# A change to a kernel

A Trainium2 kernel in raw Bass. Each change is traced through the code before it is run; then its result is given, and at the end why.

## The kernel

This version passes the check below. Parts that the changes do not touch are left out, as marked.

~~~python
from contextlib import ExitStack
import numpy as np
import concourse.bass as bass
from concourse import mybir
F32 = mybir.dt.float32
F32R = mybir.dt.float32r
I32 = mybir.dt.int32
U8 = mybir.dt.uint8
BF16 = mybir.dt.bfloat16
ALU = mybir.AluOpType
ACT = mybir.ActivationFunctionType
AX = mybir.AxisListType.X
P = 128
NB = 8
S = 512
NT = 4
D = 256
H = 16
DH = 64
NN = NB * NT
EPS = 1e-5
# ... lines 22 to 24 left out
E8, M = 8, 128
NS_E = 2 * NN + E8
# ... lines 27 to 32 stand in the diff
    matmul = transpose = activation = tensor_tensor = tensor_scalar = tensor_copy = tensor_reduce = op
    tensor_tensor_reduce = scalar_tensor_tensor = reciprocal = bn_stats = bn_aggr = memset = affine_select = op
    dma_start = indirect_dma_start = then_inc = drain = op
# ... lines 36 to 41 left out
        self.idle, self.over, self.count, self.landed = {True: [], False: []}, set(), {}, []
# ... lines 43 to 52 left out
    def did(self, name, *key):
        step = 16 if name[:2] in ("d_", "i_") else 1
        if not self.real:
            if name not in self.sem:
                self.begin(name)
            assert name not in self.over, name
            i = self.sem[name][0]
            self.count[i] += step
            assert key not in self.value[name], (name, key)
            self.value[name][key] = self.count[i]
        return self.sem[name][1], step
# ... lines 64 to 73 left out
    def wait_ge(self, *conds):
        if not self.c.real:
            return
        want = {}
        flat = list(conds)
        while flat:
            x = flat.pop(0)
            if isinstance(x, list):
                flat = x + flat
            elif x is not None:
                i, sem = self.c.sem[x[0]]
                v = self.c.value[x[0]][x[1:]]
                if v > max(self.seen.get(i, 0), want.get(i, (0, 0))[0]):
                    want[i] = (v, sem)
        for i, (v, sem) in want.items():
            self.e.wait_ge(sem, v)
            self.seen[i] = v
class Cell:
    def __init__(self, ap, *over):
        self.ap, self.over = ap, list(over)
class Use:
    def __init__(self, i, cell):
        self.i, self.ap, self.room = i, cell.ap, cell.over
class Ring:
    def __init__(self, cells):
        self.cells = [c if isinstance(c, Cell) else Cell(c) for c in cells]
        self.n, self.taken = 0, {}
    def take(self, key, *over):
        if key not in self.taken:
            i = self.n % len(self.cells)
            self.n += 1
            self.taken[key] = Use(i, self.cells[i])
            self.cells[i].over = list(over)
        return self.taken[key]
    def of(self, key):
        return self.taken[key] if key in self.taken else Use(0, self.cells[0])
class Arena:
    def __init__(self, nc, start, end):
        self.nc, self.start, self.pos, self.end = nc, start, start, end
    def __call__(self, name, shape, dt=F32):
        size = int(np.prod(shape[1:])) * mybir.dt.size(dt)
        at = (self.pos + 31) // 32 * 32
        self.pos = at + size
        assert self.pos <= self.end, (name, self.pos, self.end)
        return self.nc.alloc_sbuf_tensor_at(name, list(shape), dt, offset=at)
# ... lines 119 to 127 left out
def at(name, *key):
    return (name, *key)
# ... lines 130 to 154 left out
def cols(t):
    return t[tuple(slice(None) for _ in t.shape)]
# ... lines 157 to 204 left out
def last_heads():
# ... lines 206 to 208 left out
    one = list(weave((head_middle(b, 0), 11), (head_middle(b, 1), 11), (head_front(b, 2), 2))) + list(head_front(b, 3))
# ... lines 210 to 215 stand in the diff
    half = H // 2
    last = NB * half
    def step(m):
# ... lines 219 to 222 left out
        turn = lambda *lots: [("turn_p", o[0], 2 * o[1] + j, lot) for j, lot in lots] if old else []
# ... lines 224 to 230 left out
        end = done and d[1] == half - 1
# ... lines 232 to 260 left out
    sb, top = Arena(nc, k.base, k.split), Arena(nc, k.split, k.hi)
# ... lines 262 to 310 left out
    k.ob.cells[0].over = [at("nvwo_mm", 0)]
    k.zt = top("zt", [P, D])
# ... lines 313 to 316 left out
        cell.over = [at("wn1", 0), at("wn1", 1)]
    for step, *key in k.order1 + k.tail1:
        if step in ("hs", "hv"):
# ... lines 320 to 327 left out
def ln_tiles(sb, tag, n):
    return [dict(st=sb(f"{tag}st{i}", [P, NT, 6]), mv=sb(f"{tag}mv{i}", [P, NT, 2]),
                 ve=sb(f"{tag}ve{i}", [P, NT]), rs=sb(f"{tag}rs{i}", [P, NT])) for i in range(n)]
def sync_one(k, sp, w):
    ins, did = k.ins, k.c.did
# ... lines 333 to 359 left out
def sync_one_steps(k, sp, w, order):
    ins, did = k.ins, k.c.did
    xv = ins["x"].rearrange("b (t p) d -> b p t d", p=P)
    for step, *key in order:
        if step == "keys":
            b = key[0]
            if b + 1 < NB:
                w.wait_ge(at("turn_x", b, 0), at("turn_x", b, 1))
                sp.dma_start(cols(k.xin), xv[b + 1]).then_inc(*did("d_xin", b + 1))
# ... lines 369 to 374 stand in the diff
        elif step == "turn_o" and key[0] < NB - 1:
# ... lines 376 to 378 left out
            sp.dma_start(x.ap[:, :], ins["x"][b, t * P:(t + 1) * P, :]).then_inc(*did(f"d_xr{t % 2}", b, t))
        elif step == "x1":
            b, t = key
            w.wait_ge(at("x1", b, t))
            sp.dma_start(k.x1d[b * NT + t], x1_tile(k, b, t)).then_inc(*did(f"d_x1_{t % 2}", b, t))
def tensor_one(k, pe, w, order):
    did, ident = k.c.did, k.ident
# ... lines 386 to 443 left out
                          start=False, stop=True, tile_position=(DH * j, 0)).then_inc(*did("S", b, p, t, j))
# ... lines 445 to 540 left out
    did = k.c.did
# ... lines 542 to 591 left out
                dv.tensor_tensor_reduce(pb.ap[:, j, SEG[t]:SEG[t] + n], rS.of(("S", b, p, t, j)).ap[:, 0:n],
                                        k.bias[:, h, CAUSAL[t]:CAUSAL[t + 1]], -1.0, sn.ap[:, t, h:h + 1], ALU.add, ALU.min,
                                        ms.ap[:, 0, j, t:t + 1]).then_inc(*did("ttr", b, p, t, j))
# ... lines 595 to 626 left out
                dv.tensor_scalar(k.hn[:, 2 * u + j, :], k.acc[u][:, j * D:(j + 1) * D], n["mv"][:, j, 0:1], n["rs"][:, j:j + 1],
                                 ALU.subtract, ALU.mult).then_inc(*did("norm_o", b, 2 * u + j))
# ... lines 629 to 633 left out
        elif step in ("hs", "hv"):
# ... lines 635 to 666 left out
def ln_stats(k, dv, w, tag, key, n, srcs):
    did = k.c.did
    for i, s in enumerate(srcs):
        dv.bn_stats(n["st"][:, i, :], s).then_inc(*did(tag + "_st", *key, i))
    for i in range(len(srcs)):
        w.wait_ge(at(tag + "_st", *key, i))
        dv.bn_aggr(n["mv"][:, i, :], n["st"][:, i, :]).then_inc(*did(tag + "_ag", *key, i))
    w.wait_ge(at(tag + "_ag", *key, len(srcs) - 1))
    dv.tensor_scalar(n["ve"][:, 0:len(srcs)], n["mv"][:, 0:len(srcs), 1], EPS, None, ALU.add).then_inc(*did(tag + "_ve", *key))
# ... lines 676 to 686 left out
        one, two = q3[:, 4 * u:4 * u + 4, :].unsqueeze(2).broadcast_to([P, 4, H, 16]), k3.unsqueeze(1).broadcast_to([P, 4, H, 16])
# ... lines 688 to 691 left out
        one, two = s3[:, 4 * u:4 * u + 4, :].unsqueeze(2).broadcast_to([P, 4, 16, H]), v3.unsqueeze(1).broadcast_to([P, 4, 16, H])
# ... lines 693 to 711 left out
    did = k.c.did
# ... lines 713 to 813 left out
    did = k.c.did
# ... lines 815 to 825 left out
            po.tensor_tensor(n["rs"][:, 0:NT], n["ve"][:, 0:NT], k.mhalf[:, 0:NT], ALU.pow).then_inc(*did("lnx_rs", *key))
            w.wait_ge(at("minus", 0))
            po.tensor_tensor(k.nmr[:, :], n["mv"][:, :, 0], k.minus[:, :], ALU.mult).then_inc(*did("lnx_ne", *key))
            w.wait_ge(at("lnx_rs", *key), at("lnx_ne", *key))
            po.tensor_tensor(k.nmr[:, :], k.nmr[:, :], n["rs"][:, 0:NT], ALU.mult).then_inc(*did("lnx_nm", *key))
# ... lines 831 to 833 left out
            po.tensor_tensor(n["rs"][:, 0:2], n["ve"][:, 0:2], k.mhalf[:, 0:2], ALU.pow).then_inc(*did("lno_rs", *key))
        elif step == "clear" and key[0] == 0:
            po.memset(k.zt[:, :], 0.0).then_inc(*did("zero", 0))
        elif step in ("hs", "hv"):
# ... lines 838 to 851 left out
GT = GB * NT
LOT = ((0, 3 * NT), (3 * NT, NN - NT), (NN - NT, NN))
# ... lines 854 to 858 left out
SENT = (1, 1, 2, 1, 2, 2, 1, 2, 0, 2, 1)
def order_tail():
    start, one, two, end = last_heads()
    turns = [("r_init",)] + [(x, b) for b in range(NB - 1) for x in ("r_turn", "r_score", "r_back")]
    rows = [[("scatter", n) for n in range(*lots)] for lots in LOT]
    early = rows[0] + rows[1]
# ... lines 865 to 875 left out
    for n, part in enumerate(two):
# ... lines 877 to 881 left out
        early = early[SENT[n]:]
    out += chain
    for part in end:
        out += part + [next(share)] + early[:2]
        early = early[2:]
    out += early
    b = NB - 1
    out += [("r_turn", b), ("r_score", b), ("r_back", b)] + routes(LAST)[:-1] + [next(share), ("count", LAST)]
# ... lines 890 to 896 stand in the diff
    k.exc, k.inc = [None] * len(LOT), [None] * len(LOT)
    k.order2 = order_two(share)
    k.yd = nc.dram_tensor("y_scratch", [NN, P, D], F32).ap()
    k.yed = nc.dram_tensor("ye_scratch", [NS_E * P, D], F32).ap()
    k.wt = sb("ew_wt", [P, 2, E8])
    k.wg = sb("ew_wg", [DH, E8])
# ... lines 903 to 908 stand in the diff
    k.upper = sb("ew_upper", [P, P])
    k.thr = sb("ew_thr", [P, 2 * NN])
    k.iota = sb("ew_iota", [P, NS_E])
# ... lines 912 to 924 left out
    k.tot = sb("e_tot", [P, 4, E8])
# ... lines 926 to 936 left out
    k.kk = Ring([low(f"e_kk{i}", [P, 2, 2, M]) for i in range(3)])
    k.aS = Ring([low(f"e_aS{i}", [P, 2, P]) for i in range(3)])
    k.eys = Ring([low(f"e_ys{i}", [P, 2, D]) for i in range(3)])
    k.bank = [Cell(k.ps[:, i, :]) for i in range(8)]
# ... lines 941 to 945 left out
    at_ = Arena(nc, k.base, k.base + 17 * 1024)
# ... lines 947 to 953 left out
    k.mb1 = at_("mw_b1", [P, D])
    k.mx = at_("m_x", [P, NT, D])
# ... lines 956 to 960 left out
def sync_two(k, sp, w, order):
    did, ins = k.c.did, k.ins
    def load(name, i, dst, src):
        sp.dma_start(dst, src).then_inc(*did("d_" + name, i))
    for step, *key in order:
        if step == "e_weights":
# ... lines 967 to 974 left out
            load("shared", 1, cols(k.su), ins["sh_up"].rearrange("(c p) m -> p c m", p=P))
            load("shared", 2, cols(k.sd), ins["sh_down"].rearrange("(c p) m -> p c m", p=P))
            load("tables", 0, cols(k.upper), ins["c_upper"])
# ... lines 978 to 983 stand in the diff
            load("mw", 7, cols(k.mwv), ins["wi_v"].rearrange("(c p) n -> p c n", p=P))
            load("mw", 1, cols(k.mbqk), ins["bi_qk"])
            load("mw", 2, cols(k.mbv), row(ins["bi"][2 * D:3 * D]))
# ... lines 987 to 992 left out
        elif step == "e_load":
            for x in range(E8):
                g4 = k.gu[:, x, :].rearrange("p (c k m) -> p c k m", c=2, k=2)
                sp.dma_start(g4[:, :, 0, :], ins["moe_gate"][x].rearrange("(c p) m -> p c m", p=P)).then_inc(*did("d_gu", 2 * x))
                sp.dma_start(g4[:, :, 1, :], ins["moe_up"][x].rearrange("(c p) m -> p c m", p=P)).then_inc(*did("d_gu", 2 * x + 1))
                sp.dma_start(k.dn[:, x, :], ins["moe_down"][x]).then_inc(*did("d_dn", x))
        elif step == "shared":
            i = key[0]
            if i >= 3 and i % 2 == 1:
# ... lines 1002 to 1007 stand in the diff
                y = k.eys.of(j - 3)
                w.wait_ge(at("e_yc", j - 3))
                sp.dma_start(k.yed[pairs_of(j - 3), :].rearrange("(u p) d -> p u d", p=P), y.ap[:, :, :]).then_inc(*did(f"d_eys{(j - 3) % 3}", j - 3))
def tensor_two(k, pe, w, order):
    did, ident = k.c.did, k.ident
# ... lines 1013 to 1119 left out
def vector_two(k, dv, w, order):
    did = k.c.did
    for step, *key in order:
# ... lines 1123 to 1129 left out
        elif step in ("r_soft", "r_rank", "r_cnt", "r_oh"):
# ... lines 1131 to 1153 left out
        elif step == "count":
# ... lines 1155 to 1160 stand in the diff
            i = key[0] - 1
# ... lines 1162 to 1182 left out
def wide8(t, n):
    return t.unsqueeze(1).broadcast_to([P, n, E8])
def count(k, dv, w, g):
    did = k.c.did
    n0, n1 = LOT[g]
# ... lines 1188 to 1199 left out
    inc, exc, row = c[a], c[1 - a], c[2]
# ... lines 1201 to 1223 left out
def slots(k, dv, w):
    did = k.c.did
    n = 2 * NN
    tot, nt, first, base = [k.tot[:, i, :] for i in range(4)]
# ... lines 1228 to 1240 left out
    te, own, at_ = [k.tev[:, i, :] for i in range(3)]
# ... lines 1242 to 1260 left out
    did = k.c.did
    n0, n1 = LOT[g]
    n, row = 2 * (n1 - n0), k.cum[g][2]
# ... lines 1264 to 1272 left out
def route(k, dv, w, step, g):
    did = k.c.did
    n0, n1 = LOT[g]
    GT = n1 - n0
# ... lines 1277 to 1293 left out
        own = lv.unsqueeze(3).broadcast_to([P, GT, E8, E8])
# ... lines 1295 to 1300 left out
        prior = k.before[:, :, :].unsqueeze(1).broadcast_to([P, GT, E8, E8])
# ... lines 1302 to 1312 left out
    did = k.c.did
# ... lines 1314 to 1363 left out
    did = k.c.did
# ... lines 1365 to 1384 left out
G4 = 4
# ... lines 1386 to 1391 left out
def period(b):
# ... lines 1393 to 1430 left out
    if b == NB - 3:
        load = [x for e in range(E8) for x in (("g_w1", e), ("g_w2", e))] + [("g_b1",)]
# ... lines 1433 to 1456 left out
def order_three():
    first = lambda b: [x for part in fetch_steps(b).values() for x in part]
# ... lines 1459 to 1465 left out
def setup_three(k, nc, ins):
    sb = Arena(nc, k.end2, k.hi)
# ... lines 1468 to 1471 left out
    at_y = (sb.pos + 31) // 32 * 32
    k.yT = sb("m_yT", [P, 2, S])
    k.myg = Ring([sb(f"m_yg{i}", [P, D]) for i in range(4)])
    at_q = sb.pos
    k.q2 = Ring([sb(f"m_q{i}", [P, S]) for i in range(12)])
    at_k = sb.pos
    k.k2 = Ring([sb(f"m_k{i}", [P, S]) for i in range(12)])
    for i in range(12):
        k.k2.cells[i].over = [at("m_k0", i)]
    at_v = sb.pos
    k.va = Ring([sb(f"m_va{i}", [P, NT, H, 32]) for i in range(3)])
    for i in range(3):
        k.va.cells[i].over = [at("m_va1", i)]
    k.mmx = Ring([sb(f"m_mx{i}", [P, NT, P]) for i in range(3)])
    for i in range(3):
        k.mmx.cells[i].over = [at("m_mx0", i)]
    at_p = sb.pos
    k.pt = Ring([sb(f"m_pt{i}", [P, G4, S]) for i in range(2)])
    k.of = sb("m_of", [P, S])
# ... lines 1491 to 1495 left out
    end = (sb.pos + 31) // 32 * 32
# ... lines 1497 to 1499 left out
    done = [at("m_exp", NB - 1, G4 - 1, NT - 1, j) for j in range(2)]
# ... lines 1501 to 1510 stand in the diff
    return dict(st=n["st"][:, t:t + 1, :], mv=n["mv"][:, t:t + 1, :], ve=n["ve"][:, t:t + 1], rs=n["rs"][:, t:t + 1])
# ... lines 1512 to 1514 left out
    did, ins = k.c.did, k.ins
# ... lines 1516 to 1548 left out
def tensor_three(k, pe, w, order):
    did, ident = k.c.did, k.ident
    for step, *key in order:
# ... lines 1552 to 1575 left out
        elif step == "m_max":
            b, g, t, half = key
            ring, q, kk = score_ring(k, b), k.q2.of((b, g)), k.k2.of((b, g))
# ... lines 1579 to 1653 left out
def vector_three(k, dv, w, order):
    did = k.c.did
    for step, *key in order:
# ... lines 1657 to 1670 left out
                dv.scalar_tensor_tensor(k.mx[:, t, :], y.ap[:, :], k.egate[:, n:n + 1], k.mx[:, t, :], ALU.mult, ALU.add).then_inc(*did("m_ga", b, t, u))
# ... lines 1672 to 1709 left out
        elif step == "f_norm":
            b, t = key
            z, n = k.zb[t].of((b, t)), tile_norm(k, t)
# ... lines 1713 to 1719 stand in the diff
def scalar_three(k, ac, w, order):
    did, ins = k.c.did, k.ins
    for step, *key in order:
        if step == "m_init":
            w.wait_ge(at("d_mw", 6))
            for i in range(12):
                ac.activation(k.k2.cells[i].ap[:, :], k.mbqk[:, G4 + 1:G4 + 2].broadcast_to([P, S]), ACT.Copy).then_inc(*did("m_k0", i))
# ... lines 1727 to 1732 left out
        elif step == "p_qk":
# ... lines 1734 to 1736 left out
            ac.activation(u.ap[:, :], one_bank(prep_ring(k, b).of(("qk", b, g)).ap), ACT.Identity, bias=k.mbq[:, g:g + 1],
                          scale=k.mbqk[:, G4:G4 + 1]).then_inc(*did("m_qkc", b, g))
# ... lines 1739 to 1754 left out
def gpsimd_three(k, po, w, order):
    did = k.c.did
    for step, *key in order:
# ... lines 1758 to 1774 left out
        elif step == "f_out":
# ... lines 1776 to 1778 left out
            po.tensor_tensor(n["rs"][:, 0:1], n["ve"][:, 0:1], k.mhalf[:, 0:1], ALU.pow).then_inc(*did("lnm_rs", b, t))
        elif step == "f_norm" and key[0] < NB - 1:
            b, t = key
            z = k.zb[t].of((b, t))
            w.wait_ge(at("m_xn", b, t))
# ... lines 1784 to 1815 stand in the diff
    k.cw = e["mx"]("h_cw", [P, NN, E8])
    k.hoh = e["mx"]("h_oh", [P, NN, E8])
# ... lines 1818 to 1831 stand in the diff
    k.hupper = e["end"]("hw_upper", [P, P])
    k.hthr = e["end"]("hw_thr", [P, NN])
# ... lines 1834 to 1858 stand in the diff
        sp.dma_start(dst, src).then_inc(*did("d_" + name, i))
    for step, *key in order:
        if step == "h_tables":
# ... lines 1862 to 1867 left out
            load("htab", 0, cols(k.hbefore), ins["c_before"])
            load("htab", 1, cols(k.hupper), ins["c_upper"])
            load("htab", 2, cols(k.hthr), ins["c_thr"][:, 0:NN])
# ... lines 1871 to 1900 stand in the diff
        if step == "h_turn":
            b = key[0]
            for c in range(2):
                m = k.hA.take(("turn", b, c), at("h_xT", b, c))
                w.wait_ge(at(f"d_hx2{b}", 0) if b < NB - 2 else at("m_lb" if b < NB - 1 else "m_lv", b, NT - 1), m.room)
# ... lines 1906 to 1908 left out
        elif step == "h_score":
            b = key[0]
# ... lines 1911 to 1917 stand in the diff
            l = k.hlgT.of(b)
            g = hlot(b)
            if b * NT == HLOT[g][0]:
# ... lines 1921 to 1927 left out
        elif step == "h_count":
# ... lines 1929 to 1932 left out
            w.wait_ge(at("h_oh", g), at("d_htab", 4), at("h_ones", 0), m.room)
            pe.matmul(m.ap[:, 0:n], k.hupper[:, :], flat, start=True, stop=True).then_inc(*did("hc_mm", g, 0))
            pe.matmul(m.ap[:, 256:256 + n], k.hones[:, :], flat, start=True, stop=True).then_inc(*did("hc_mm", g, 1))
        elif step == "h_expert":
            j = key[0]
# ... lines 1938 to 1946 stand in the diff
            if 0 <= j - 1 < NS_H:
# ... lines 1948 to 1956 left out
            if 0 <= j - 3 < NS_H:
# ... lines 1958 to 1963 left out
                i.then_inc(*did("h_o", n))
            if 0 <= j - 2 < NS_H:
                n = j - 2
                q, m = k.hhb.of(n), k.hT4.take(("e", n), at("h_relu", n))
                w.wait_ge(at("h_hb", n), m.room)
# ... lines 1969 to 1981 stand in the diff
        if step == "h_tables":
# ... lines 1983 to 1985 left out
        elif step == "h_count":
# ... lines 1987 to 1994 stand in the diff
                n = j - 1
                w.wait_ge(at("h_tei", 0))
                k.hreg_v[n] = dv.value_load(k.htei[0:1, n:n + 1], min_val=0, max_val=E8 - 1)
                q = k.hhb.take(n, at("h_hT_t", n))
                w.wait_ge(at("h_h", n), at("d_hw", E8, 0), q.room)
# ... lines 2000 to 2036 stand in the diff
# ... lines 2037 to 2044 left out
    inc, exc, row_ = c[a], c[1 - a], c[2]
# ... lines 2046 to 2065 left out
    dv.tensor_copy(k.hsposi[:, n0:n1], k.hspos[:, n0:n1]).then_inc(*did("hc_pos", g))
    k.exch[g], k.inch[g] = exc, inc
def hslots(k, dv, w):
    did = k.c.did
    tot, nt, first, base = [k.htot[:, i, :] for i in range(HLAST, HLAST + 4)]
    n = HLOT[HLAST][1] - HLOT[HLAST][0]
    w.wait_ge(at("hc_more", HLAST))
    dv.tensor_tensor(tot, k.htot[:, HLAST - 1, :], k.inch[HLAST][:, n - 1, :], ALU.add).then_inc(*did("hs_tot", 0))
    w.wait_ge(at("hs_tot", 0))
    dv.tensor_tensor(k.hmore[:, :, :], tot.unsqueeze(2).broadcast_to([P, E8, NN]),
                     k.hthr[:, :].unsqueeze(1).broadcast_to([P, E8, NN]), ALU.is_gt).then_inc(*did("hs_tot", 1))
    w.wait_ge(at("hs_tot", 1))
    dv.tensor_reduce(nt, k.hmore[:, :, :], AX, ALU.add).then_inc(*did("hs_tot", 2))
    w.wait_ge(at("hs_tot", 2))
    dv.tensor_tensor(k.hmore[:, :, 0:E8], k.hbefore[:, :, :], wide8(nt, E8), ALU.mult).then_inc(*did("hs_tot", 3))
# ... lines 2081 to 2118 stand in the diff
    G, X, n = 4, 2, n1 - n0
    l, s_, wv = k.hlg[:, n0:n1, :], k.hsm[:, :, n0:n1, :], k.cw[:, n0:n1, :]
# ... lines 2121 to 2125 left out
    w.wait_ge(at("m_AV", NB - 2, G4 - 1, NT - 1), at("m_mT", NB - 1, G4 - 1))
# ... lines 2127 to 2168 left out
    dv.tensor_tensor(pairs[:, :, :, 1], quad(7), pairs[:, :, :, 0], ALU.subtract).then_inc(*did("hg_out", g))
def scalar_four(k, ac, w, order):
    did, ins = k.c.did, k.ins
    for step, *key in order:
        if step == "h_turn":
            b = key[0]
            xt = k.hxT.take(b, at("h_lg", b))
# ... lines 2176 to 2182 stand in the diff
            w.wait_ge(at("h_lg", b), at("m_mT", NB - 1, G4 - 1), l.room)
            ac.activation(l.ap[:, :], k.hA.of(("score", b)).ap[0:12, :], ACT.Identity, bias=k.bgx[:, 0:1]).then_inc(*did("h_lgT", b))
# ... lines 2185 to 2189 left out
        elif step == "h_expert":
            j = key[0]
            if j < NS_H:
                t = k.hsT.take(j, at("h_h", j))
                w.wait_ge(at("h_sT_t", j), t.room)
                ac.activation(t.ap[:, :, :], k.hX.of(("e", j)).ap[:, 0:D].rearrange("p (c k) -> p c k", c=2), ACT.Copy).then_inc(*did("h_sT", j))
            if 0 <= j - 2 < NS_H:
                n = j - 2
# ... lines 2198 to 2237 stand in the diff
        self.nc, self.ins, self.out = nc, ins, out
        self.c = Counts(nc, ctx)
        self.fence = ctx.enter_context(nc.semaphore("fence"))
# ... lines 2241 to 2246 stand in the diff
        self.ident = sb("ident", [P, P])
        self.mhalf = sb("mhalf", [P, NT])
        self.epos = sb("e_pos2", [P, 2 * NN], I32)
        self.egate = sb("e_gate2", [P, 2 * NN])
        self.base = sb.pos
        self.ereg, self.hreg, self.hreg_v = {}, {}, {}
# ... lines 2253 to 2256 left out
def row(v):
    return v.rearrange("(o n) -> o n", o=1).broadcast_to([P, v.shape[0]])
# ... lines 2259 to 2355 left out
    before = np.tril(np.ones((8, 8), np.float32), -1)
# ... lines 2357 to 2373 left out
    rows = np.stack([np.where(place < 16, 0.25, 1.0), place == 16], 1).astype(np.float32)
# ... lines 2375 to 2401 left out
    ins = {k: nc.dram_tensor("in_" + k, v.shape, mybir.dt.from_np(v.dtype), kind="ExternalInput").ap()
           for k, v in arrays.items()}
    out = nc.dram_tensor("out_y", (NB, S, D), F32, kind="ExternalOutput").ap()
# ... lines 2405 to 2407 left out
~~~

## The check

Each version is built for the chip and then run in the instruction-level simulator with its race detector on. The run must end, and the outputs must be finite and agree with the reference within bounds. A version can fail by a data race, a semaphore race, a deadlock, NaN or inf, wrong values, a read of memory that it has not written, or a refusal by the build. The simulator fills memory that was never written with NaN and refuses most reads of bytes that still belong to an earlier tile. The race detector takes semaphore waits and drains, with what follows from them, as order. Queue order serves between TensorE's matmuls and transposes, except in the row-tile case below; on another engine it does not order a compute instruction's write after an earlier compute instruction's read, whatever the distance. It also counts as data races, when nothing orders them, two engines on one PSUM bank and 32-partition quadrant, reads included; two matmuls from different row tiles of one tiling mode into one bank and quadrant; and two Pool instructions in which different Q7 cores both read or both write the same 16 partitions, the cores being counted from each operand's start partition. A wait on an engine's compute instruction covers its earlier compute instructions. Most reads of SBUF or PSUM bytes last written under another tensor's name are refused, padding included.

## Change 1, to the kernel above

~~~diff
--- before.py
+++ after.py
@@ -27,6 +27,7 @@
 CAP = NN * P
 F = 512
 NS_H = NN + E8 - 1
+ROW = D + 2
 class Dry:
     def op(self, *a, **k):
         return self
@@ -210,6 +211,7 @@
     two = list(weave((head_middle(b, 2), 11), (head_middle(b, 3), 11), (head_back(b, 0), 3), (head_back(b, 1), 3)))
     return start, one, two, list(weave((head_back(b, 2), 3), (head_back(b, 3), 3)))
 CLEARS = 32
+HROWS = 6
 def order_one():
     out = [("ln_x", 0), ("norm_x", 0), ("fold_key",), ("turn_x", 0, 0), ("turn_x", 0, 1), ("keys", 0), ("vals", 0),
            ("fold_value",), ("queries", 0, 0)]
@@ -369,6 +371,13 @@
             m8 = k.mrow.of(b)
             w.wait_ge(m8.room)
             sp.dma_start(m8.ap[:, :], ins["mask"][b:b + 1, :].bitcast(U8).broadcast_to([P, S])).then_inc(*did(f"d_mrow{b % 2}", b))
+        elif step == "clear":
+            w.wait_ge(at("zero", 0))
+            n = HROWS * P
+            rows = k.xhd.rearrange("a b -> (a b)").rearrange("(n d) -> n d", d=D)
+            for i in range(key[0], E8 * CAP * ROW // (D * n), CLEARS):
+                sp.dma_start(rows[i * n:(i + 1) * n, :].rearrange("(n p) d -> p n d", p=P),
+                             k.zt[:, :].unsqueeze(1).broadcast_to([P, HROWS, D])).then_inc(*did("d_zh", i))
         elif step == "x_last":
             for t in range(NT):
                 sp.dma_start(x1_tile(k, NB - 1, t), ins["x"][NB - 1, t * P:(t + 1) * P, :]).then_inc(*did("d_xl", t))
@@ -890,7 +899,8 @@
     return out + rows[LAST] + [("slots",)], list(share)
 def order_two(share):
     out = [("mha_load",)] + share + [("expert", j) for j in range(4)] + [(x, g) for x in ("gate", "places") for g in range(len(LOT))]
-    return out + [("expert", j) for j in range(4, NS_E // 2 + 3)]
+    return out + [x for j in range(4, NS_E // 2 + 3) for x in
+                  ([("expert", j)] + ([("keep", j // 3 - 2)] if j % 3 == 0 and 0 <= j // 3 - 2 < NB else []))]
 def setup_two(k, nc, ins):
     sb, low = Arena(nc, k.split, k.hi), Arena(nc, k.base + 17 * 1024, k.split)
     k.tail, share = order_tail()
@@ -903,6 +913,7 @@
     k.cT = sb("ew_cT", [DH, NB])
     k.before = sb("ew_before", [P, E8, E8])
     k.ex1 = sb("e_x1", [P, NN, D])
+    k.ec2 = sb("ew_c2", [P, D])
     k.sg = sb("ew_sg", [P, 2, 2 * M])
     k.su = sb("ew_su", [P, 2, 2 * M])
     k.sd = sb("ew_sd", [P, 2, D])
@@ -978,6 +989,7 @@
             load("tables", 1, cols(k.thr), ins["c_thr"][:, 0:2 * NN])
             load("tables", 2, cols(k.iota), ins["c_iota"][:, 0:NS_E])
             load("tables", 3, cols(k.place), ins["c_place"])
+            load("ec2", 0, cols(k.ec2), row(ins["ln2_b"]))
         elif step == "mha_load":
             w.wait_ge(at("x1", NB - 1, NT - 1))
             load("mw", 0, cols(k.mwqk), ins["wi_qk"].rearrange("(c p) n -> p c n", p=P))
@@ -1002,6 +1014,10 @@
                 b = (i - 3) // 2
                 w.wait_ge(at("sh_y", b, 1))
                 sp.dma_start(k.yd[b * NT:(b + 1) * NT].rearrange("t p d -> p t d"), cols(k.yb.of(b).ap)).then_inc(*did(f"d_yd{b % 2}", b))
+        elif step == "keep":
+            b = key[0]
+            w.wait_ge(at("e_keep", b))
+            load("x1c", b, k.x1c[b * NT:(b + 1) * NT].rearrange("t p d -> p t d"), k.ex1[:, b * NT:(b + 1) * NT, :])
         elif step == "expert":
             j = key[0]
             if 0 <= j - 3 < NS_E // 2:
@@ -1155,6 +1171,11 @@
             count(k, dv, w, key[0])
         elif step == "slots":
             slots(k, dv, w)
+        elif step == "keep":
+            b = key[0]
+            x = k.ex1[:, b * NT:(b + 1) * NT, :]
+            w.wait_ge(at("i_sc", NN - 1, 1), at("d_ec2", 0))
+            dv.tensor_tensor(x, x, k.ec2[:, :].unsqueeze(1).broadcast_to([P, NT, D]), ALU.add).then_inc(*did("e_keep", b))
         elif step == "places":
             places(k, dv, w, key[0])
         elif step == "shared":
@@ -1501,10 +1522,15 @@
     k.qF = Ring([Cell(k.ps[:, 4, :], done), Cell(k.ps[:, 5, :], done), Cell(k.ps[:, 7, :], at("m_of", NB - 1, G4 - 1)), k.qM.cells[0]])
     four = 4 * S * 4
     area = lambda at, n: Arena(nc, at, at + n)
-    k.x2a = [area(at_q + 2 * four, four), area(at_k, four), area(at_q, four), area(at_k + 2 * four, four)]
-    k.early = dict(y=area(at_y, four), v2=area(at_v + 2 * four, four), mx=area(at_v + 3 * four, 3 * NT * P * 4),
-                   v0=area(at_v, four), end=Arena(nc, end, k.hi))
-    k.spare = [area(at_q + four, four), area(at_k + four, four), area(at_v + four, four), Arena(nc, at_p, end),
+    y, q, kk = area(at_y, 2 * four), area(at_q + 2 * four, 2 * four), area(at_k + 2 * four, four + 64)
+    late = area(at_q + four, four)
+    k.hxT = Ring([[y(f"h_xT0{c}", [P, S]) for c in range(2)], [q(f"h_xT10", [P, S]), None]])
+    k.x2b = [q(f"h_x2_{b}", [P, NT, ROW]) for b in range(3)] + [y(f"h_x2_{b}", [P, NT, ROW]) for b in (3, 4)]
+    k.x2b += [kk(f"h_x2_{b}", [P, NT, ROW]) for b in (5, 6)] + [late("h_x2_7", [P, NT, ROW])]
+    k.hxT.cells[1].ap[1] = y("h_xT11", [P, S])
+    k.early = dict(q=q, v2=area(at_v + 2 * four, four), mx=area(at_v + 3 * four, 3 * NT * P * 4),
+                   v0=area(at_v + 64, four - 64), end=Arena(nc, end, k.hi))
+    k.spare = [late, area(at_k + four, four), area(at_v + four, four), Arena(nc, at_p, end),
                Arena(nc, k.base, k.end2), k.early["end"]]
 def tile_norm(k, t):
     n = k.lnm[0]
@@ -1713,7 +1739,7 @@
             if b == NB - 1:
                 dv.scalar_tensor_tensor(z.ap[:, :], z.ap[:, :], n["mv"][:, 0, 0:1], k.mg1[:, :], ALU.subtract, ALU.mult).then_inc(*did("m_xn", b, t))
                 w.wait_ge(at("lnm_rs", b, t), at("m_xn", b, t))
-                dv.scalar_tensor_tensor(k.x2b[b][:, t, :], z.ap[:, :], n["rs"][:, 0:1], k.mb1[:, :], ALU.mult, ALU.add).then_inc(*did("m_lv", b, t))
+                dv.scalar_tensor_tensor(k.x2b[b][:, t, 0:D], z.ap[:, :], n["rs"][:, 0:1], k.mb1[:, :], ALU.mult, ALU.add).then_inc(*did("m_lv", b, t))
                 continue
             w.wait_ge(at("lnm_rs", b, t))
             dv.tensor_scalar(z.ap[:, :], z.ap[:, :], n["mv"][:, 0, 0:1], n["rs"][:, 0:1], ALU.subtract, ALU.mult).then_inc(*did("m_xn", b, t))
@@ -1784,32 +1810,21 @@
             po.tensor_tensor(z.ap[:, :], z.ap[:, :], k.mg1[:, :], ALU.mult).then_inc(*did("m_lg", b, t))
             w.wait_ge(at("m_lg", b, t))
             if b >= NB - 2:
-                w.wait_ge([at("m_ST", NB - 3, G4 - 1, NT - 1, i) for i in range(2)])
-            out = z.ap[:, :] if b < NB - 2 else k.x2b[b][:, t, :]
+                w.wait_ge([at("m_ST", NB - 3, G4 - 1, NT - 1, i) for i in range(2)], at("m_AV", NB - 2, G4 - 1, NT - 1))
+            out = z.ap[:, :] if b < NB - 2 else k.x2b[b][:, t, 0:D]
             po.tensor_tensor(out, z.ap[:, :], k.mb1[:, :], ALU.add).then_inc(*did("m_lb", b, t))
 HLOT = ((0, NN - 2 * NT), (NN - 2 * NT, NN - NT), (NN - NT, NN))
 HLAST = len(HLOT) - 1
+HX, HZ, HG = 10, 6, 4
 def hlot(b):
     return max(0, b - (NB - 3))
 def count_ring(k, g):
     return k.hX if g == 1 else k.hA
 def order_four():
-    out = [("h_more",)] + [("h_expert", j) for j in range(4)] + [("h_places", g) for g in range(len(HLOT))]
-    out += [("h_expert", j) for j in range(4, NS_H + 3)]
-    out += [("h_collect", n) for n in range(NT)]
-    for b in range(NB):
-        out += [("h_sum", n) for n in range(b * NT, (b + 1) * NT)]
-        if b + 1 < NB:
-            out += [("h_collect", n) for n in range((b + 1) * NT, (b + 2) * NT)]
-        out.append(("h_norm", b))
-    return out
+    return [("h_more",)] + [("h_expert", j) for j in range(NS_H + 6)] + [("h_end",)]
 def setup_four(k, nc, ins):
     k.order4 = order_four()
-    k.ysd = nc.dram_tensor("ys_scratch", [NS_H * P, D], F32).ap()
-    two = [[a(f"h_x2_{2 * i + j}", [P, NT, D]) for j in range(2)] for i, a in enumerate(k.x2a)]
-    k.x2b = [x for x2 in two for x in x2]
     e, sb = k.early, Spaces(*k.spare)
-    k.hxT = Ring([e["y"](f"h_xT{i}", [P, 2, S]) for i in range(2)])
     k.hsm = e["v2"]("h_sm", [P, 13, NN, 4])
     k.hlg = e["v2"]("h_lg", [P, NN, 12])
     k.hlgT = Ring([e["mx"](f"h_lgT{i}", [12, S]) for i in range(2)])
@@ -1818,14 +1833,13 @@
     k.hcum = [[e["v0"](f"h_cum{g}{i}", [P, n1 - n0, E8]) for i in range(3)] for g, (n0, n1) in enumerate(HLOT)]
     k.hmore = e["v0"]("h_more", [P, E8, NN])
     k.hin = e["v0"]("h_in", [P, NS_H, E8])
+    k.hin2 = e["q"]("h_in2", [P, NS_H, E8])
     k.htot = e["v0"]("h_tot", [P, HLAST + 4, E8])
-    k.hte = e["v0"]("h_te", [P, 3, NS_H])
+    k.hte = e["v0"]("h_te", [P, 5, NS_H])
     k.hgix = e["v0"]("h_gix", [P, NS_H], I32)
     k.htei = e["v0"]("h_tei", [P, NS_H], I32)
     k.hspos = e["v0"]("h_spos", [P, NN])
     k.hsposi = e["v0"]("h_sposi", [P, NN], I32)
-    k.hposi = e["v0"]("h_posi", [P, NN], I32)
-    k.gsum = e["v0"]("h_gsum", [P, NN])
     k.wgx = e["end"]("hw_gx", [P, 2, 12])
     k.bgx = e["end"]("hw_bgx", [12, 1])
     k.hbefore = e["end"]("hw_before", [P, E8, E8])
@@ -1834,25 +1848,21 @@
     k.hiota = e["end"]("hw_iota", [P, NS_H])
     k.hplace = e["end"]("hw_place", [P, E8 + 1])
     k.hones = e["end"]("h_ones", [P, P])
-    k.hxr = sb("h_xr", [P, NN, D])
     k.b2 = sb("hw_b2", [P, E8 * D])
     k.g2 = sb("hw_g2", [P, D])
-    k.c2 = sb("hw_c2", [P, D])
     k.hsT = Ring([sb(f"h_sT{i}", [P, 2, P]) for i in range(3)])
-    k.hxs = Ring([sb(f"h_xs{i}", [P, D]) for i in range(4)])
+    k.hxs = Ring([sb(f"h_xs{i}", [P, ROW]) for i in range(HX)])
     k.hhb = Ring([sb(f"h_hb{i}", [P, F]) for i in range(2)])
     k.hhT = Ring([sb(f"h_hT{i}", [P, 4, P]) for i in range(2)])
-    k.hys = Ring([sb(f"h_ys{i}", [P, D]) for i in range(3)])
-    k.lnh = ln_tiles(sb, "h_ln", 2)
+    k.hz = Ring([sb(f"h_z{i}", [P, D]) for i in range(HZ)])
+    k.hxg = Ring([sb(f"h_xg{i}", [P, D]) for i in range(HG)])
+    k.lnh = ln_tiles(sb, "h_ln", 3)
     bank = [Cell(k.ps[:, i, :], at("m_max", NB - 1, G4 - 1, NT - 1, 1) if i < 4 else None) for i in range(8)]
     for i in (2, 3):
         bank[i].over = [at("m_exp", NB - 1, G4 - 1, NT - 1, j) for j in range(2)]
     k.hA, k.hB = Ring(bank[0:1]), Ring(bank[1:2])
     k.hX, k.hH, k.hT4, k.hD = [Ring(bank[i:i + 2]) for i in (0, 2, 4, 6)]
-    k.hZ = Ring(bank)
     k.exch, k.inch = [None] * len(HLOT), [None] * len(HLOT)
-    k.hyg = Ring([sb(f"h_yg{i}", [P, D]) for i in range(8)])
-    k.hdg = Ring([sb(f"h_dg{i}", [P, P]) for i in range(8)])
 def sync_four(k, sp, w, order):
     did, ins = k.c.did, k.ins
     def load(name, i, dst, src):
@@ -1871,30 +1881,16 @@
             load("htab", 3, cols(k.hiota), ins["c_iota"][:, 0:NS_H])
             load("htab", 4, cols(k.hplace), ins["c_place"])
         elif step == "h_load":
-            w.wait_ge([at("m_ST", NB - 2, G4 - 1, NT - 1, i) for i in range(2)])
+            w.wait_ge([at("m_ST", NB - 2, G4 - 1, NT - 1, i) for i in range(2)], at("m_AV", NB - 2, G4 - 1, NT - 1))
+            w.wait_ge(at("m_v", NB - 1, 1), at("m_ga", NB - 1, NT - 1, 1))
             for b in range(NB - 2):
                 w.wait_ge([at(f"d_x2_{t}", b, t) for t in range(NT)])
-                load(f"hx2{b}", 0, cols(k.x2b[b]), k.x2d[b * NT:(b + 1) * NT].rearrange("t p d -> p t d"))
+                load(f"hx2{b}", 0, k.x2b[b][:, :, 0:D], k.x2d[b * NT:(b + 1) * NT].rearrange("t p d -> p t d"))
         elif step == "h_more":
             load("b2", 0, cols(k.b2), row(ins["b2"].rearrange("x d -> (x d)")))
             load("g2", 0, cols(k.g2), row(ins["ln2_g"]))
-            load("c2", 0, cols(k.c2), row(ins["ln2_b"]))
-        elif step == "h_expert":
-            j = key[0]
-            if j % NT == 1 and j // NT < NB:
-                b = j // NT
-                w.wait_ge(at("h_sT_t", j - 1))
-                load(f"hxr{b}", 0, k.hxr[:, b * NT:(b + 1) * NT, :], k.x1d[b * NT:(b + 1) * NT].rearrange("t p d -> p t d"))
-            if 0 <= j - 3 < NS_H:
-                n = j - 3
-                w.wait_ge(at("h_yb", n))
-                sp.dma_start(k.ysd[n * P:(n + 1) * P, :], k.hys.of(n).ap[:, :]).then_inc(*did(f"d_hys{n % 3}", n))
-        elif step == "h_norm":
-            b = key[0]
-            w.wait_ge(at("h_res", b, NT - 1))
-            sp.dma_start(k.out[b].rearrange("(t p) d -> p t d", p=P), k.hxr[:, b * NT:(b + 1) * NT, :]).then_inc(*did("d_out", b))
-            if b == NB - 1:
-                w.wait_ge(at("d_out", b))
+        elif step == "h_end":
+            w.wait_ge([at(f"i_out{n % HZ}", n) for n in range(NS_H - HZ, NS_H)])
 def tensor_four(k, pe, w, order):
     did, ident = k.c.did, k.ident
     for step, *key in order:
@@ -1911,7 +1907,7 @@
             m, xt = k.hA.take(("score", b), at("h_lgT", b)), k.hxT.of(b)
             w.wait_ge(at("h_xT", b, 1), at("d_gx", 8), at("d_bg", 0), at("d_bx", 0), m.room)
             for c in range(2):
-                i = pe.matmul(m.ap[0:12, :], k.wgx[:, c, :], xt.ap[:, c, :], start=(c == 0), stop=(c == 1))
+                i = pe.matmul(m.ap[0:12, :], k.wgx[:, c, :], xt.ap[c][:, :], start=(c == 0), stop=(c == 1))
             i.then_inc(*did("h_lg", b))
         elif step == "h_back":
             b = key[0]
@@ -1938,9 +1934,9 @@
             if j < NS_H:
                 if j == 0:
                     for n in range(NS_H):
-                        k.hxs.take(n, at("h_sT_t", n))
+                        k.hxs.take(n, at("h_sT_t", n), at("h_z", n), at(f"i_hxg{n % HG}", n), at(f"i_out{n % HZ}", n))
                 x, m = k.hxs.of(j), k.hX.take(("e", j), at("h_sT", j))
-                w.wait_ge(at(f"i_hxs{j % 4}", j), m.room)
+                w.wait_ge(at(f"i_hxs{j % HX}", j), m.room)
                 for c in range(2):
                     i = pe.transpose(m.ap[:, c * P:(c + 1) * P], x.ap[:, c * P:(c + 1) * P], ident[:, :])
                 i.then_inc(*did("h_sT_t", j))
@@ -1969,13 +1965,6 @@
                 for f in range(4):
                     i = pe.transpose(m.ap[:, f * P:(f + 1) * P], q.ap[:, f * P:(f + 1) * P], ident[:, :])
                 i.then_inc(*did("h_hT_t", n))
-        elif step == "h_sum":
-            n = key[0]
-            m, y, g = k.hZ.take(n, at("h_cen", n)), k.hyg.of(n), k.hdg.of(n)
-            w.wait_ge(m.room)
-            pe.matmul(m.ap[:, 0:D], ident[:, :], k.x2b[n // NT][:, n % NT, :], start=True, stop=False)
-            w.wait_ge(at(f"i_hyg{n % 8}", n), at("h_dg", n))
-            pe.matmul(m.ap[:, 0:D], g.ap[:, :], y.ap[:, :], start=False, stop=True).then_inc(*did("h_z", n))
 def vector_four(k, dv, w, order):
     did = k.c.did
     for step, *key in order:
@@ -1987,8 +1976,6 @@
             hcount(k, dv, w, key[0])
         elif step == "h_slots":
             hslots(k, dv, w)
-        elif step == "h_places":
-            hplaces(k, dv, w, key[0])
         elif step == "h_expert":
             j = key[0]
             if 0 <= j - 1 < NS_H:
@@ -2000,37 +1987,40 @@
                 dv.tensor_tensor(q.ap[:, :], k.hH.of(("e", n)).ap, k.b1[:, bass.ds(k.hreg_v[n] * F, F)], ALU.add).then_inc(*did("h_hb", n))
             if 0 <= j - 3 < NS_H:
                 n = j - 3
-                y = k.hys.take(n, at(f"d_hys{n % 3}", n))
-                w.wait_ge(at("h_o", n), at("d_b2", 0), y.room)
-                dv.tensor_tensor(y.ap[:, :], k.hD.of(("e", n)).ap[:, 0:D], k.b2[:, bass.ds(k.hreg_v[n] * D, D)], ALU.add).then_inc(*did("h_yb", n))
-            if 0 <= j - 6 < NN:
-                n = j - 6
-                w.wait_ge(at(f"d_hxr{n // NT}", 0), at("d_c2", 0))
-                dv.tensor_tensor(k.hxr[:, n, :], k.hxr[:, n, :], k.c2[:, :], ALU.add).then_inc(*did("h_xrb", n))
-        elif step == "h_norm":
-            b = key[0]
-            ns, n = range(b * NT, (b + 1) * NT), k.lnh[b % 2]
-            w.wait_ge([at("h_z", i) for i in ns])
-            if b >= 2:
-                w.wait_ge(at("h_res", b - 2, NT - 1))
-            ln_stats(k, dv, w, "lnh", key, n, [k.hZ.of(i).ap[:, 0:D] for i in ns])
-            w.wait_ge(at("d_g2", 0), at("i_hsc", NN - 1))
-            for i, z in enumerate(ns):
-                dv.scalar_tensor_tensor(k.x2b[b][:, i, :], k.hZ.of(z).ap[:, 0:D], n["mv"][:, i, 0:1], k.g2[:, :],
-                                        ALU.subtract, ALU.mult).then_inc(*did("h_cen", z))
-            w.wait_ge(at("lnh_rs", b), at("h_xrb", NN - 1))
-            for i, z in enumerate(ns):
-                w.wait_ge(at("h_cen", z))
-                dv.scalar_tensor_tensor(k.hxr[:, z, :], k.x2b[b][:, i, :], n["rs"][:, i:i + 1], k.hxr[:, z, :],
-                                        ALU.mult, ALU.add).then_inc(*did("h_res", b, i))
+                i, l, x = n % 2, k.lnh[n // 2 % 3], k.hxs.of(n).ap
+                z = k.hz.take(n, at(f"i_out{n % HZ}", n))
+                w.wait_ge(at("h_o", n), at("d_b2", 0), z.room)
+                dv.tensor_tensor(z.ap[:, :], k.hD.of(("e", n)).ap[:, 0:D], k.b2[:, bass.ds(k.hreg_v[n] * D, D)], ALU.add).then_inc(*did("h_yb", n))
+                w.wait_ge(at("h_yb", n), at(f"i_hxs{n % HX}", n))
+                dv.scalar_tensor_tensor(z.ap[:, :], z.ap[:, :], x[:, D:D + 1], x[:, 0:D], ALU.mult, ALU.add).then_inc(*did("h_z", n))
+                w.wait_ge(at("h_z", n))
+                dv.bn_stats(l["st"][:, i, :], z.ap[:, :]).then_inc(*did("h_st", n))
+                w.wait_ge(at("h_st", n))
+                dv.bn_aggr(l["mv"][:, i, :], l["st"][:, i, :]).then_inc(*did("h_ag", n))
+                w.wait_ge(at("h_ag", n), at("d_g2", 0))
+                if last_of_two(n):
+                    dv.tensor_scalar(l["ve"][:, 0:i + 1], l["mv"][:, 0:i + 1, 1], EPS, None, ALU.add).then_inc(*did("h_ve", n // 2))
+                dv.scalar_tensor_tensor(z.ap[:, :], z.ap[:, :], l["mv"][:, i, 0:1], k.g2[:, :], ALU.subtract, ALU.mult).then_inc(*did("h_cen", n))
+            for n in ended(j):
+                z, l = k.hz.of(n), k.lnh[n // 2 % 3]
+                w.wait_ge(at("h_cen", n), at("h_rs", n // 2), at(f"i_hxg{n % HG}", n))
+                dv.scalar_tensor_tensor(z.ap[:, :], z.ap[:, :], l["rs"][:, n % 2:n % 2 + 1], k.hxg.of(n).ap[:, :], ALU.mult, ALU.add).then_inc(*did("h_res", n))
+def last_of_two(n):
+    return n % 2 == 1 or n == NS_H - 1
+def ended(j):
+    p = (j - 5) // 2
+    return [n for n in (2 * p, 2 * p + 1) if n < NS_H] if j >= 5 and j % 2 == 1 else []
 def hcount(k, dv, w, g):
     did = k.c.did
     n0, n1 = HLOT[g]
     n = n1 - n0
     cw, oh = k.cw[:, n0:n1, :], k.hoh[:, n0:n1, :]
-    w.wait_ge(at("hg_out", g))
+    w.wait_ge(at("hg_out", g), at("d_htab", 4))
     dv.tensor_scalar(oh, cw, 0.0, None, ALU.is_gt).then_inc(*did("h_oh", g))
-    dv.tensor_reduce(k.gsum[:, n0:n1], cw, AX, ALU.add).then_inc(*did("h_gs", g))
+    for b in range(n0 // NT, n1 // NT):
+        dv.tensor_reduce(k.x2b[b][:, :, D:D + 1].rearrange("p t o -> p (t o)"), k.cw[:, b * NT:(b + 1) * NT, :], AX, ALU.add).then_inc(*did("h_gs", b))
+        dv.tensor_scalar(k.x2b[b][:, :, D + 1:D + 2].rearrange("p t o -> p (t o)").bitcast(I32), k.hiota[:, b * NT:(b + 1) * NT],
+                         float(P), k.hplace[:, E8:E8 + 1], ALU.mult, ALU.add).then_inc(*did("h_id", b))
     mr, mt = [count_ring(k, g).of(("count", g)).ap[:, i:i + n * E8].rearrange("p (t x) -> p t x", x=E8) for i in (0, 256)]
     w.wait_ge(at("hc_mm", g, 1))
     c = k.hcum[g]
@@ -2081,38 +2071,33 @@
     w.wait_ge(at("hs_tot", 3))
     dv.tensor_reduce(first, k.hmore[:, :, 0:E8], AX, ALU.add).then_inc(*did("hs_first", 0))
     w.wait_ge(at("hs_first", 0))
-    dv.tensor_scalar(base, first, 128.0, None, ALU.mult).then_inc(*did("hs_base", 0))
-    te, own, at_ = [k.hte[:, i, :] for i in range(3)]
-    dv.tensor_tensor(k.hin[:, :, :], k.hiota[:, :].unsqueeze(2).broadcast_to([P, NS_H, E8]), wide8(first, NS_H),
+    te, own, at_, end, slot = [k.hte[:, i, :] for i in range(5)]
+    dv.tensor_scalar(base[:, 0:1], nt[:, E8 - 1:E8], first[:, E8 - 1:E8], 1.0, ALU.add, ALU.subtract).then_inc(*did("hs_base", 0))
+    dv.scalar_tensor_tensor(tot, tot, 1.0, k.hplace[:, 0:E8], ALU.subtract, ALU.add).then_inc(*did("hs_tot", 4))
+    w.wait_ge(at("hs_base", 0))
+    dv.tensor_scalar(slot, k.hiota[:, :], base[:, 0:1], None, ALU.min).then_inc(*did("hs_slot", 0))
+    w.wait_ge(at("hs_slot", 0))
+    dv.tensor_tensor(k.hin[:, :, :], slot.unsqueeze(2).broadcast_to([P, NS_H, E8]), wide8(first, NS_H),
                      ALU.is_ge).then_inc(*did("hs_in", 0))
-    w.wait_ge(at("hs_in", 0))
+    w.wait_ge(at("hs_in", 0), at("hs_tot", 4))
     dv.tensor_reduce(te, k.hin[:, :, :], AX, ALU.add).then_inc(*did("hs_te", 0))
+    dv.tensor_tensor(k.hin2[:, :, :], k.hin[:, :, :], wide8(tot, NS_H), ALU.mult).then_inc(*did("hs_in2", 0))
     w.wait_ge(at("hs_te", 0))
     dv.tensor_tensor(k.hin[:, :, :], k.hin[:, :, :], wide8(first, NS_H), ALU.mult).then_inc(*did("hs_in", 1))
     dv.tensor_scalar(te, te, 1.0, None, ALU.subtract).then_inc(*did("hs_te", 1))
+    w.wait_ge(at("hs_in2", 0))
+    dv.tensor_reduce(end, k.hin2[:, :, :], AX, ALU.max).then_inc(*did("hs_end", 0))
     w.wait_ge(at("hs_in", 1))
     dv.tensor_reduce(own, k.hin[:, :, :], AX, ALU.max).then_inc(*did("hs_own", 0))
     w.wait_ge(at("hs_own", 0), at("hs_te", 1))
-    dv.tensor_tensor(at_, k.hiota[:, :], own, ALU.subtract).then_inc(*did("hs_own", 1))
+    dv.tensor_tensor(at_, slot, own, ALU.subtract).then_inc(*did("hs_own", 1))
     dv.tensor_copy(k.htei[:, :], te).then_inc(*did("h_tei", 0))
     w.wait_ge(at("hs_own", 1))
-    dv.tensor_scalar(at_, at_, float(NN - 1), float(P), ALU.min, ALU.mult).then_inc(*did("hs_own", 2))
+    dv.tensor_scalar(at_, at_, float(P), k.hplace[:, E8:E8 + 1], ALU.mult, ALU.add).then_inc(*did("hs_own", 2))
     w.wait_ge(at("hs_own", 2))
     dv.scalar_tensor_tensor(own, te, float(CAP), at_, ALU.mult, ALU.add).then_inc(*did("hs_own", 3))
-    w.wait_ge(at("hs_own", 3))
-    dv.tensor_scalar(k.hgix[:, :], own, k.hplace[:, E8:E8 + 1], None, ALU.add).then_inc(*did("hgix", 0))
-def hplaces(k, dv, w, g):
-    did = k.c.did
-    n0, n1 = HLOT[g]
-    n, row_ = n1 - n0, k.hcum[g][2]
-    w.wait_ge(at("hs_base", 0))
-    dv.tensor_tensor(row_[:, :, :], k.exch[g][:, :, :], wide8(k.htot[:, HLAST + 3, :], n), ALU.add).then_inc(*did("hp_row", g, 0))
-    w.wait_ge(at("hp_row", g, 0))
-    dv.tensor_tensor(row_[:, :, :], row_[:, :, :], k.hoh[:, n0:n1, :], ALU.mult).then_inc(*did("hp_row", g, 1))
-    w.wait_ge(at("hp_row", g, 1))
-    dv.tensor_reduce(k.hspos[:, n0:n1], row_[:, :, :], AX, ALU.add).then_inc(*did("hp_row", g, 2))
-    w.wait_ge(at("hp_row", g, 2))
-    dv.tensor_copy(k.hposi[:, n0:n1], k.hspos[:, n0:n1]).then_inc(*did("h_posi", g))
+    w.wait_ge(at("hs_own", 3), at("hs_end", 0))
+    dv.tensor_tensor(k.hgix[:, :], own, end, ALU.min).then_inc(*did("hgix", 0))
 def gating(k, dv, w, g):
     did = k.c.did
     n0, n1 = HLOT[g]
@@ -2176,7 +2161,7 @@
             w.wait_ge(at("m_v", NB - 1, 1), [at("m_ga", NB - 1, NT - 1, 1)])
             for c in range(2):
                 w.wait_ge(at("h_tr", b, c), xt.room)
-                ac.activation(xt.ap[:, c, :], k.hA.of(("turn", b, c)).ap, ACT.Copy).then_inc(*did("h_xT", b, c))
+                ac.activation(xt.ap[c][:, :], k.hA.of(("turn", b, c)).ap, ACT.Copy).then_inc(*did("h_xT", b, c))
         elif step == "h_score":
             b = key[0]
             l = k.hlgT.take(b, at("h_lgb", b))
@@ -2198,40 +2183,41 @@
                 t = k.hhT.take(n, at("h_o", n))
                 w.wait_ge(at("h_hT_t", n), t.room)
                 ac.activation(t.ap[:, :, :], k.hT4.of(("e", n)).ap.rearrange("p (f k) -> p f k", f=4), ACT.Relu).then_inc(*did("h_relu", n))
-        elif step == "h_collect":
-            n = key[0]
-            g = k.hdg.take(n, at("h_z", n))
-            w.wait_ge(at("h_gs", HLAST), g.room)
-            ac.activation(g.ap[:, :], k.ident[:, :], ACT.Copy, scale=k.gsum[:, n:n + 1]).then_inc(*did("h_dg", n))
 def gpsimd_four(k, po, w, order):
     did = k.c.did
     for step, *key in order:
         if step == "h_scatter":
             n = key[0]
-            w.wait_ge(at("hc_pos", hlot(n // NT)))
-            po.indirect_dma_start(k.xed, bass.IndirectOffsetOnAxis(ap=k.hsposi[:, n:n + 1], axis=0), k.x2b[n // NT][:, n % NT, :],
+            w.wait_ge(at("h_gs", n // NT), at("h_id", n // NT), at("hc_pos", hlot(n // NT)))
+            po.indirect_dma_start(k.xhd, bass.IndirectOffsetOnAxis(ap=k.hsposi[:, n:n + 1], axis=0), k.x2b[n // NT][:, n % NT, :],
                                   None).then_inc(*did("i_hsc", n))
         elif step == "h_expert":
             j = key[0]
             def fetch(n):
                 x = k.hxs.of(n)
                 w.wait_ge(at("hgix", 0), at("i_hsc", NN - 1), x.room)
-                po.indirect_dma_start(x.ap[:, :], None, k.xed, bass.IndirectOffsetOnAxis(ap=k.hgix[:, n:n + 1], axis=0)).then_inc(*did(f"i_hxs{n % 4}", n))
+                po.indirect_dma_start(x.ap[:, :], None, k.xhd, bass.IndirectOffsetOnAxis(ap=k.hgix[:, n:n + 1], axis=0)).then_inc(*did(f"i_hxs{n % HX}", n))
             if j == 0:
                 for n in range(3):
                     fetch(n)
+            if 0 <= j - 6 < NS_H:
+                n = j - 6
+                w.wait_ge(at("h_res", n), at(f"i_out{(n - 1) % HZ}", n - 1) if n else None)
+                po.indirect_dma_start(k.out.rearrange("b s d -> (b s) d"), bass.IndirectOffsetOnAxis(ap=k.hxs.of(n).ap[:, D + 1:D + 2].bitcast(I32), axis=0),
+                                      k.hz.of(n).ap[:, :], None).then_inc(*did(f"i_out{n % HZ}", n))
             if j + 3 < NS_H:
                 fetch(j + 3)
-        elif step == "h_collect":
-            n = key[0]
-            y = k.hyg.take(n, at("h_z", n))
-            w.wait_ge([at(f"d_hys{i % 3}", i) for i in range(NS_H - 3, NS_H)], at("h_posi", HLAST), y.room)
-            po.indirect_dma_start(y.ap[:, :], None, k.ysd, bass.IndirectOffsetOnAxis(ap=k.hposi[:, n:n + 1], axis=0)).then_inc(*did(f"i_hyg{n % 8}", n))
-        elif step == "h_norm":
-            b = key[0]
-            n = k.lnh[b % 2]
-            w.wait_ge(at("lnh_ve", b))
-            po.tensor_tensor(n["rs"][:, 0:NT], n["ve"][:, 0:NT], k.mhalf[:, 0:NT], ALU.pow).then_inc(*did("lnh_rs", b))
+            if 0 <= j - 1 < NS_H:
+                n = j - 1
+                x, r = k.hxs.of(n), k.hxg.take(n, at("h_res", n))
+                w.wait_ge(at(f"i_hxs{n % HX}", n), r.room)
+                po.indirect_dma_start(r.ap[:, :], None, k.x1c.rearrange("t p d -> (t p) d"),
+                                      bass.IndirectOffsetOnAxis(ap=x.ap[:, D + 1:D + 2].bitcast(I32), axis=0)).then_inc(*did(f"i_hxg{n % HG}", n))
+            if 0 <= j - 3 < NS_H and last_of_two(j - 3):
+                p, l = (j - 3) // 2, k.lnh[(j - 3) // 2 % 3]
+                c = (j - 3) % 2 + 1
+                w.wait_ge(at("h_ve", p), at("mhalf", 0))
+                po.tensor_tensor(l["rs"][:, 0:c], l["ve"][:, 0:c], k.mhalf[:, 0:c], ALU.pow).then_inc(*did("h_rs", p))
 ONE = frozenset("x_last turn_h lat q2 kv2 hs hs_soft hs_sum hv hv_end turn_o x1".split())
 class Kernel:
     def __init__(self, nc, ctx, ins, out):
@@ -2241,6 +2227,8 @@
         self.ps = ctx.enter_context(nc.psum_tensor("ps", [P, 8, 512], F32))
         self.x1d = nc.dram_tensor("x1_scratch", [NN, P, D], F32).ap()
         self.x2d = nc.dram_tensor("x2_scratch", [NN, P, D], F32).ap()
+        self.x1c = nc.dram_tensor("x1c_scratch", [NN, P, D], F32).ap()
+        self.xhd = nc.dram_tensor("xh_scratch", [E8 * CAP, ROW], F32).ap()
         self.xed = nc.dram_tensor("xe_scratch", [E8 * CAP, D], F32).ap()
         self.lo, self.hi = nc.sbuf_base, nc.sbuf_usable_end
         sb = Arena(nc, self.lo, self.hi)
~~~

### Trace

1. The diff, hunk by hunk.
- `ROW = D + 2` = 258 and `HROWS = 6`.
- Sync "clear" steps write `k.xhd` from `k.zt`, counted on `d_zh`.
- "keep" steps enter phase two: `k.ec2`, the in-place add on `k.ex1` (`e_keep`) and a store to `k.x1c` (`d_x1c`).
- `setup_three` moves `hxT` and `x2b` into areas y, q, kk and late. `v0` starts 64 bytes later.
- `m_lv` and `m_lb` write columns 0:D. `m_lb` gains an `m_AV` wait.
- Phase four loses `ysd`, `hposi`, `gsum`, `hxr`, `c2`, `hys`, `hyg`, `hdg`, `hZ`, `h_sum`, `h_collect` and `h_norm`. It gains `hin2`, five rows of `hte`, `hz`, `hxg`, three `lnh` and `h_end`.
- `hcount` writes columns D and D+1. `hslots` is rewritten and `hplaces` removed.
- Scatter and gather use `xhd`. Pool gathers `x1c` and scatters `out`.

2. Clear count. `E8 * CAP * ROW` = 8·4096·258 = 8454144, and `D * n` = 256·768 = 196608, so the quotient is exactly 43. Keys 0..31 with stride 32 give i = 0..42 once each, and no tail is left. `zero` orders the memset before the reads. No printed line waits for `d_zh`; the phase ends and the `landed` bookkeeping are left out, so this stays open. The same holds for `d_x1c`.

3. Space. `four` = 8192 bytes.
- y (16384): h_xT00 and h_xT01 take 4096, two x2 tiles of 4128 reach 12352, h_xT11 reaches 14400.
- q (16384): h_xT10 takes 2048, three x2 tiles reach 14432, and `h_in2` (39·8·4 = 1248) reaches 15680.
- kk (8256): two tiles of 4128, exactly full.
- late: 4128 of 8192.
- v0 (8128): 3072 + 1024 + 1248 + 192 + 780 + 156 + 156 + 128 + 128, with padding 6912.

All fit.

4. Do the moved x2 tiles overwrite live data? q2 and k2 have 12 cells, so b=6 uses cells 0..3 and b=7 uses cells 4..7. Area y past 8192 is q2 cells 0..3, and q covers q2 8..11 and k2 0..3. `h_load` waits for `m_ST` of NB-2, which ends the b=6 scores. It also waits `m_v` of NB-1 and the last `m_ga`, which covers yT and myg. kk covers k2 8..11 plus 64 bytes of va0, whose last user is b=6; the new `m_AV` wait covers that both in `h_load` and in `m_lb`. x2_7 lies on q2 4..7 and is written by `m_lv` of b=7, whose input needs all of that batch's attention. h_xT11, on q2 cells 2 and 3, is written after `h_tr`, which waits `d_hx21`, itself issued after the `m_ST` wait. Each overlay has its wait.

5. Row tail. `h_gs` writes column D and `h_id` writes column D+1 as I32: 128·n + p from `hiota` and `hplace`. Both tables are covered by `d_htab` 4, the full count of the five loads. Scatter waits `h_gs`, `h_id` and `hc_pos`, so all 258 columns are written first. The id matches row (t p) of `x1c` and row (b s) of `out`. The merge of a strided t with a size-1 o rests on the builder, and the Trainium skill does not say how it treats that.

6. Values in `hslots`. `base[:, 0:1]` = nt[7] + first[7] − 1, the last used tile, and `slot` clamps to it, so trailing empty experts stay out of `hin`. `te` is the last expert with first ≤ slot. If `hplace[:, e]` is e·CAP, `end` is that expert's last row, and `min` repeats the last token in padding lanes. Repeated lanes scatter identical rows, so whichever lands is right (the Trainium skill's DMA page says one of the duplicates lands). Scatters of `out` are serialised by the wait on `i_out` of n−1. Values look right.

7. Ordering in `hslots`, instruction by instruction on DVE.
- `hs_in` 0 writes `k.hin`. The wait on `hs_in` 0 and `hs_tot` 4 follows.
- `hs_te` 0 reduces `k.hin` into `te`.
- `dv.tensor_tensor(k.hin2[:, :, :], k.hin[:, :, :], wide8(tot, NS_H), ALU.mult)` reads all of `k.hin` and increments `hs_in2`.
- `w.wait_ge(at("hs_te", 0))` follows.
- `dv.tensor_tensor(k.hin[:, :, :], k.hin[:, :, :], wide8(first, NS_H), ALU.mult)` writes all of `k.hin` and increments `hs_in` 1.

Does anything order the `hs_in2` read before the `hs_in` 1 write? The wait names `hs_te` 0, which was issued before `hs_in2`, so it covers the reduction and earlier instructions but not the multiply. The wait on `hs_in2` 0 comes only after the write, beside `hs_end`. No other engine's event intervenes. The check states that queue order off TensorE does not order a write after an earlier read, whatever the distance. The 39·8 elements overlap completely, so this is an unordered read and write of `k.hin`. In the earlier version only the reduction read `hin` before the in-place multiply, and its wait sufficed; the added reader took that away.

8. The other new in-place uses. `tot` is rewritten by `hs_tot` 4 after `hs_tot` 1, its only reader, was waited. `te` is rewritten by `hs_te` 1, and `hs_te` 0 was waited. `at_` and `own` follow waits on `hs_own` 1 and 2. In the expert loop z goes `h_yb`, `h_z`, `h_st`, `h_ag`, `h_cen`, `h_res`, each with a wait before the next write. `lnh` slot p+3 reuses slot p after `h_rs` and `h_cen` of p were waited in `ended`. These hold.

9. Rings and progress. `hxs` has 10 cells; `fetch(j + 3)` at j=7 reuses cell 0 and needs `i_out` 0, issued at j=6. `hz` has 6 cells: z of n=6 at j=9 needs `i_out` 0, also from j=6. `hxg` has 4 cells: the take of n=4 at j=5 needs `h_res` 0, made by DVE at j=5 from `h_rs` 0, issued by Pool at j=4. The take of n=5 at j=6 needs `h_res` 1, also made at j=5. For the last, n=38, `last_of_two` fires at j=41, `ended(43)` finishes it and Pool scatters at j=44, the last step. No cycle appears.

10. Weighing. The certain fault is the one in step 7, present on every schedule because it follows from missing order and not from timing. The unseen ordering of `d_zh` and `d_x1c` is only possible, and would be the same kind of failure. Values, space and progress give no competing fault. The forecast is a data race on `k.hin` between the `hs_in2` read and the `hs_in` 1 write.

Verdict before the run: it fails with a data race (chance of passing: 5 in 100).

### Result

The version passed the check. It also gave the right result on a Trainium2 chip.

## Why change 1 passed

A near version failed with a data race:

~~~text
RaceCondition: Single-core race (core 0)
WRITE(out_y) without proper synchronization with prior op WRITE(out_y) that updates s123 to 112, but this WRITE only waited on s123 >= 96. Both are SDMA packets (numbered per (queue, engine) ring, over the whole run, in the order their producers registered them): prior is packet #346 on SWDGE queue 0 (qPoolDynamic) engine 0; current is packet #347 on SWDGE queue 0 (qPoolDynamic) engine 0: same ring (engine 0), but no packet from #346 up to (not including) #347 carries DMB or WB, and a bit on the later packet itself orders nothing before it. Remedy: DMB or WB on the earlier packet (or one betwe [cut]
[cut]
~~~

From that version to this one (the hunks that bear on the fault; 2 others are left out):

~~~diff
--- before.py
+++ after.py
@@ -2195,5 +2203,5 @@
             if 0 <= j - 6 < NS_H:
                 n = j - 6
-                w.wait_ge(at("h_res", n))
+                w.wait_ge(at("h_res", n), at(f"i_out{(n - 1) % HZ}", n - 1) if n else None)
                 po.indirect_dma_start(k.out.rearrange("b s d -> (b s) d"), bass.IndirectOffsetOnAxis(ap=k.hxs.of(n).ap[:, D + 1:D + 2].bitcast(I32), axis=0),
                                       k.hz.of(n).ap[:, :], None).then_inc(*did(f"i_out{n % HZ}", n))
~~~

The easiest place to break is the final scatter. `dv.tensor_scalar(slot, k.hiota[:, :], base[:, 0:1], None, ALU.min)` makes unused trailing tiles repeat the last used one, so two scatters can write the same rows of `out`. The passing line is `w.wait_ge(at("h_res", n), at(f"i_out{(n - 1) % HZ}", n - 1) if n else None)`: scatter n is issued only after the full completion count of scatter n−1, and that chain orders all 39.

The near version waited only on `h_res`. Through the room of `hz`, that covers scatter n−6. The message fits: the prior write brings s123 to 112 = 7·16, while the later one knows only 96 = 6·16. If s123 had counted nothing before its `i_out` name, seven increments point to n = 36, 37 or 38 as the prior write, and then to 36 or 37, since a later scatter must follow; the code that hands out semaphores is left out, so this is only likely. Both packets are neighbours on one ring. The deciding rule is in the message and in the Trainium skill's DMA page: a shared ring does not order two writes, a completion wait does.

The hunks left out add eight lines before this one, as many as `HROWS` and the `xhd` clear, so the near version probably lacked the clear; its message does not concern that, and no run shown tests the clear alone.

The trace in hindsight. Step 7 went wrong. It took the `hs_in2` read of `k.hin` and the in-place write counted as `hs_in` 1 for a certain race, because the wait between them names only `hs_te` 0. The missing direct wait is really there in the print, but the detector reported nothing. The exact reason the detector did not report the pair is not shown. What print offers is this: both instructions sit on the Vector engine, and the later one reads and writes the same elements in the same order. That made certainty unjustified, without proving the pair safe.

Step 6 did find the real risk and its closing line, but gave it one sentence and never asked what scatter n would know without the wait. Step 10 should have ranked that access as the riskiest. The byte sums of step 3 and the 43 clears of step 2 recount correctly.

To carry over. When indirect scatters can repeat destination rows across DMAs, as with clamped trailing tiles, check that each waits for the previous one's completion; buffer reuse waits reach back only as far as the ring is deep.
